# A change to a kernel

A Trainium2 kernel in raw Bass. Each change is traced through the code before it is run; then its result is given, and at the end why.

## The inputs

From the reference program:

~~~python
kernel_name = 'mk_gnn_ffn_d2_gnn_r32_2c0970'
~~~

The reference program's inputs, by name, type and shape:

~~~text
x: float32 [625, 512]
src: int32 [20625]
dst: int32 [20625]
node_vec1: float32 [625, 1]
L0_gnn_W1: float32 [512, 512]
L0_gnn_b1: float32 [512]
L0_gnn_W2: float32 [512, 512]
L0_gnn_b2: float32 [512]
L0_ffn_Wr: float32 [512, 8]
L0_ffn_br: float32 [8]
L0_ffn_W1: float32 [8, 512, 64]
L0_ffn_b1: float32 [8, 64]
L0_ffn_W2: float32 [8, 64, 512]
L0_ffn_b2: float32 [8, 512]
L1_gnn_f_w1: float32 [64, 16]
L1_gnn_f_b1: float32 [16]
L1_gnn_f_w2: float32 [16, 16]
L1_gnn_f_b2: float32 [16]
L1_gnn_s1_w: float32 [4, 16, 512]
L1_gnn_s1_b: float32 [4, 512]
L1_gnn_b1_w: float32 [4, 16, 512]
L1_gnn_b1_b: float32 [4, 512]
L1_gnn_wq: float32 [4, 512, 512]
L1_gnn_bq: float32 [4, 512]
L1_gnn_wk: float32 [4, 512, 512]
L1_gnn_bk: float32 [4, 512]
L1_gnn_wv: float32 [4, 512, 512]
L1_gnn_bv: float32 [4, 512]
L1_gnn_wo: float32 [4, 512, 512]
L1_gnn_bo: float32 [4, 512]
L1_gnn_s2_w: float32 [4, 16, 512]
L1_gnn_s2_b: float32 [4, 512]
L1_gnn_b2_w: float32 [4, 16, 512]
L1_gnn_b2_b: float32 [4, 512]
L1_gnn_m_w1: float32 [4, 512, 512]
L1_gnn_m_b1: float32 [4, 512]
L1_gnn_m_w2: float32 [4, 512, 512]
L1_gnn_m_b2: float32 [4, 512]
L1_ffn_Ws: float32 [512, 8]
L1_ffn_bs: float32 [8]
L1_ffn_W1: float32 [8, 512, 64]
L1_ffn_b1: float32 [8, 64]
L1_ffn_W2: float32 [8, 64, 512]
L1_ffn_b2: float32 [8, 512]
~~~

## The kernel

This version passes the check below. Parts that the changes do not touch are left out, as marked.

~~~python
from contextlib import ExitStack, contextmanager
import concourse.bass as bass
from concourse import mybir
F32 = mybir.dt.float32
F16 = mybir.dt.float16
I32 = mybir.dt.int32
U32 = mybir.dt.uint32
ALU = mybir.AluOpType
ACT = mybir.ActivationFunctionType
AX_X = mybir.AxisListType.X
WSCALE = 64.0
# ... lines 12 to 18 stand in the diff
TWO_PI_PARTS = (6.28125, 0.0019350051879882812, 3.019916050561733e-07)
INV_TWO_PI = 0.15915494309189535
ROUND_MAGIC = 12582912.0
PI_SAFE = 3.1415925
class Chain:
    def __init__(self, engine, sem):
        self.engine, self.sem, self.n = engine, sem, 0
    def __call__(self, ins):
        self.n += 1
        ins.then_inc(self.sem, 1)
        self.engine.wait_ge(self.sem, self.n)
def build(nc, A, out, taps=None, upto=99):
    x_in = A["x"]
    T, D = x_in.shape
    P = 125
    NT = T // P
    K = D // 128
    E = A["L0_ffn_Wr"].shape[2]
    DFF = D // E
    NL = A["mod"].shape[0]
    C = A["f_w2"].shape[0]
    H = 4
    DH = D // H
    SCORE = float(DH) ** -0.5
    NE = A["src"].shape[0]
    NCH = NE // P
# ... lines 45 to 57 stand in the diff
            "norm1 norm2 mod_mm1 mod_mm2 mod1 mod2 yt_mm1 yt_mm2 yt_hi1 yt_hi2 yt_lo1 yt_lo2 "
            "a_mm a_f a_hi a_lo b_mm b_f b_hi b_lo c_mm c_f c_hi c_lo "
# ... lines 60 to 66 stand in the diff
        nums = [s.num for s in S.values()]
        assert nums == list(range(nums[0], nums[0] + len(nums)))
        def clear_all():
            nc.all_engine_barrier(sems_to_clear=range(nums[0], nums[0] + len(nums)))
        def sb(name, shape, dt=F32):
            return ctx.enter_context(nc.sbuf_tensor(name, shape, dt))
        ps = ctx.enter_context(nc.psum_tensor("ps", [128, 8, 512], F32))
        def bank(b, p=128, n=512):
            return ps[0:p, b, 0:n]
        def pair(b, p, n):
            return ps[0:p, b:b + 2, :].rearrange("p b n -> p (b n)")[:, 0:n]
        def blocks(b, p):
            return pair(b, p, NT * 128).rearrange("p (t n) -> p t n", n=128)[:, :, 0:P]
        x = sb("x", [P, NT, D])
        xg = sb("xg", [P, NT, D])
        y = sb("y", [P, NT, D])
        stats = sb("stats", [P, NT, 16])
        ident = sb("ident", [128, 128])
        lnc = sb("lnc", [P, NT, T])
        stage = [sb(f"stage{i}", [128, K, D])[:, :, :] for i in range(3)]
        parts = sb("parts", [128, 6, 2, K, D], F16)
        w = [parts[:, i] for i in range(6)]
        bias_col = sb("bias_col", [128, 3, K])
        bias_row = sb("bias_row", [P, 3, D])
        a_T = sb("a_T", [128, 2, K, T], F16)
        b_T = sb("b_T", [128, 2, K, T], F16)
        fbuf = sb("fbuf", [128, 4, 375])
        cond = sb("cond", [81, T], F16)
        def row_stats(dve, chain, src, t):
            chain(nc.vector.bn_stats(stats[:, t, 2:8], src[:, t, :]))
            return nc.vector.bn_aggr(stats[:, t, 0:2], stats[:, t, 2:8])
        def inv_std(dve, chain, t0, t1, unit=1.0):
            V = nc.vector
            ve, r, q, h = (stats[:, t0:t1, i] for i in range(8, 12))
            chain(V.tensor_scalar(ve, stats[:, t0:t1, 1], EPS, None, ALU.add))
            chain(V.tensor_scalar(q.bitcast(I32), ve.bitcast(I32), 1, None, ALU.logical_shift_right))
            chain(V.tensor_scalar(r.bitcast(I32), q.bitcast(I32), -1.0, float(RSQRT_MAGIC), ALU.mult, ALU.add))
            f = 1.0
            for i in range(3):
                chain(V.tensor_tensor(q, r, r, ALU.mult))
                chain(V.tensor_tensor(q, q, ve, ALU.mult))
                if i < 2:
                    chain(V.scalar_tensor_tensor(r, q, 3 / f ** 2, r, ALU.subtract, ALU.mult))
                    f = -0.5 * f ** 3
            chain(V.tensor_scalar(h, q, -0.5 * unit * f ** 3, 1.5 * unit * f, ALU.mult, ALU.add))
            chain(V.tensor_tensor(r, r, h, ALU.mult))
        def norm(src, t, dst=None):
            return nc.vector.tensor_scalar((y if dst is None else dst)[:, t, :], src[:, t, :], stats[:, t, 0:1],
                                           stats[:, t, 9:10], ALU.subtract, ALU.mult)
        def cols(g):
            return slice(GROUPS[g][0] * P, (GROUPS[g][0] + GROUPS[g][1]) * P)
        def span(t):
            return slice(t * P, (t + 1) * P)
        def mat_to_T(dst, weights, act, m, g):
            n = len(PASSES) * K
            for i in range(n):
                (wp, ap), k = PASSES[i // K], i % K
                ins = nc.tensor.matmul(dst, weights[:, wp, k, m * 128:(m + 1) * 128], act[:, ap, k, cols(g)],
                                       start=i == 0, stop=i == n - 1)
            return ins
        def mat_to_rows(dst, weights, act, t, last=True):
            n = len(PASSES) * K
            for i in range(n):
                (ap, wp), k = PASSES[i // K], i % K
                ins = nc.tensor.matmul(dst, act[:, ap, k, span(t)], weights[:, wp, k, :],
                                       start=i == 0, stop=last and i == n - 1)
            return ins
        def load_w(eng, i, src, stg):
            eng.dma_start(stage[stg], src).then_inc(S[f"w_loaded{i}"], 16)
        def split_hi(i, stg):
            nc.scalar.wait_ge(S[f"w_loaded{i}"], 16)
            split_hi_now(i, stg)
        def split_hi_now(i, stg):
            nc.scalar.activation(w[i][:, 0], stage[stg], ACT.Copy, scale=WSCALE).then_inc(S[f"w_hi{i}"], 1)
        def split_lo(i, stg):
            nc.vector.wait_ge(S[f"w_hi{i}"], 1)
            nc.vector.scalar_tensor_tensor(w[i][:, 1], stage[stg], WSCALE, w[i][:, 0],
                                           ALU.mult, ALU.subtract).then_inc(S[f"w_lo{i}"], 1)
        graph = ExitStack()
        def gsb(name, shape, dt=F32):
            return graph.enter_context(nc.sbuf_tensor(name, shape, dt))
        idx_i = gsb("idx_i", [P, 2, NCH], I32)
        src_f = gsb("src_f", [P, NCH])
        dst_f = gsb("dst_f", [P, NCH])
        dst_hi = gsb("dst_hi", [P, NCH])
# ... lines 152 to 306 stand in the diff
            if slot_free is not None:
                act.wait_ge(*slot_free)
            f = fbuf[:, u % 4, 0:n]
            if bias is None:
                nc.scalar.activation(f, src, func, scale=scale).then_inc(S[s + "_f"], 1)
            else:
                nc.scalar.activation(f, src, func, scale=scale, bias=bias).then_inc(S[s + "_f"], 1)
            act.wait_ge(S[s + "_f"], u + 1)
            nc.scalar.activation(dst[:, 0, m, where], f, ACT.Copy).then_inc(S[s + "_hi"], 1)
        def low_T(dve, s, u, dst, m, where):
            n = where.stop - where.start
            dve.wait_ge(S[s + "_hi"], u + 1)
            nc.vector.tensor_tensor(dst[:, 1, m, where], fbuf[:, u % 4, 0:n], dst[:, 0, m, where],
                                    ALU.subtract).then_inc(S[s + "_lo"], 1)
        def tr_bank(b):
            return ps[:, b, 0:K * P].rearrange("p (k n) -> p k n", k=K)
        def transpose_rows(pe, b, src, sem):
            for k in range(K):
                ins = nc.tensor.transpose(ps[:, b, k * P:(k + 1) * P], src[:, k * 128:(k + 1) * 128],
                                          ident[0:P, 0:P])
            ins.then_inc(sem, 1)
        units8 = [(g, m) for g in range(2) for m in range(K)]
# ... lines 329 to 393 stand in the diff
                with nc.Block() as block:
                    @block.sync
                    def _(sp):
                        sp.dma_start(taps["x"].rearrange("(t p) d -> p t d", p=P), x[:, :, :]).then_inc(S["stored"], 16)
                        sp.dma_start(taps["xg"].rearrange("(t p) d -> p t d", p=P), (xg if which > 2 else x)[:, :, :]).then_inc(S["stored"], 16)
                        sp.wait_ge(S["stored"], 32)
                return True
            return False
        graph.close()
        if tap_x(1):
            return
        def experts(Wr, br, W1, b1, W2, b2, top, cap, i1, i2, last):
            moe = ExitStack()
            def msb(name, shape, dt=F32):
                return moe.enter_context(nc.sbuf_tensor(name + ("a" if cap else "b"), shape, dt))
            wr_f = msb("wr_f", [128, K, E])
            wr = msb("wr", [128, 2, K, E], F16)
            br_row = msb("br_row", [P, E])
            b2_f = msb("b2_f", [E, D])
            b2_p = msb("b2_p", [E, 2, D], F16)
            prob = msb("prob", [P, NT, E])
            hot = msb("hot", [P, 3, NT, E])
            top_v = msb("top_v", [P, NT, 8])
            top_i = msb("top_i", [P, NT, 8], U32)
            top_f = msb("top_f", [P, NT, 8])
            one = msb("one", [P, 8, NT])
            sent = msb("sent", [P, NT, E], F16)
            before = msb("before", [P, 2, P], F16)
            iota_e = msb("iota_e", [P, E], I32)
            iota_f = msb("iota_f", [P, E])
            wt = msb("wt", [E, 2, T], F16)
            hid = msb("hid", [P, 2, D])
            def each(v):
                return v.unsqueeze(2).to_broadcast([P, NT, E])
            with nc.Block() as block:
                @block.sync
                def _(sp):
# ... lines 431 to 433 left out
                    sp.dma_start(bias_row[:, 1, :], b1.partition_broadcast(P)).then_inc(
# ... lines 435 to 441 left out
                    if last:
                        for t in range(NT):
                            sp.wait_ge(S["res1"], t + 1)
                            sp.dma_start(out[span(t), :], x[:, t, :]).then_inc(S["stored"], 16)
                        sp.wait_ge(S["stored"], 16 * NT)
                @block.gpsimd
                def _(pool):
                    chain = Chain(pool, S["chain_pool"])
                    nc.gpsimd.iota(iota_e[:, :], [[1, E]], base=0, channel_multiplier=0).then_inc(S["const_made"], 1)
                    chain(nc.gpsimd.memset(before[:, :, :], 1.0))
                    nc.gpsimd.affine_select(out=before[:, 0, :], in_=before[:, 0, :], compare_op=ALU.is_gt,
                                            fill=0.0, base=0, pattern=[[1, P]], channel_multiplier=-1).then_inc(
                        S["const_made"], 1)
                @block.vector
                def _(dve):
# ... lines 457 to 461 left out
                    for t in range(NT):
                        norm(x, t).then_inc(S["norm1"], 1)
# ... lines 464 to 466 left out
                    V.tensor_tensor(wr[:, 1], wr_f[:, :, :], wr[:, 0], ALU.subtract).then_inc(S["small_lo"], 1)
                    chain(V.tensor_scalar(b2_f[:, :], b2_f[:, :], WSCALE, None, ALU.mult))
                    chain(V.tensor_copy(b2_p[:, 0, :], b2_f[:, :]))
                    V.tensor_tensor(b2_p[:, 1, :], b2_f[:, :], b2_p[:, 0, :], ALU.subtract).then_inc(S["small_lo"], 1)
# ... lines 471 to 473 left out
                    for t in range(NT):
                        dve.wait_ge(S["yt_hi1"], t + 1)
                        V.tensor_tensor(a_T[:, 1, :, span(t)], tr_bank(t % 2), a_T[:, 0, :, span(t)],
                                        ALU.subtract).then_inc(S["yt_lo1"], 1)
# ... lines 478 to 483 left out
                    V.tensor_tensor(prob[:, :, :], prob[:, :, :], each(one[:, 0, :]), ALU.subtract).then_inc(
# ... lines 485 to 493 left out
                    dve.wait_ge(S["const_made"], 2)
# ... lines 495 to 519 left out
                    V.nop().then_inc(S["pos_done"], 1)
                    for t in range(NT):
# ... lines 522 to 524 left out
                        V.scalar_tensor_tensor(hid[:, t % 2, :], bank(6 + t % 2, P), 1 / WSCALE, bias_row[:, 1, :],
                                               ALU.mult, ALU.add).then_inc(S["mod1"], 1)
# ... lines 527 to 535 left out
                    V.tensor_tensor(wt3[:, 1], wtp, wt3[:, 0], ALU.subtract).then_inc(S["wt_parts"], 1)
                    for t in range(NT):
                        dve.wait_ge(S["yt_hi2"], t + 1)
                        V.tensor_tensor(b_T[:, 1, :, span(t)], tr_bank(t % 2), b_T[:, 0, :, span(t)],
                                        ALU.subtract).then_inc(S["yt_lo2"], 1)
                    for t in range(NT):
                        dve.wait_ge(S["res1_mm"], t + 1)
                        V.scalar_tensor_tensor(x[:, t, :], bank(2 + t % 2, P), 1 / WSCALE, x[:, t, :],
                                               ALU.mult, ALU.add).then_inc(S["res1"], 1)
# ... lines 545 to 548 left out
                def _(act):
# ... lines 550 to 552 left out
                    for t in range(NT):
                        act.wait_ge(S["yt_mm1"], t + 1)
                        nc.scalar.activation(a_T[:, 0, :, span(t)], tr_bank(t % 2), ACT.Copy).then_inc(S["yt_hi1"], 1)
# ... lines 556 to 560 left out
                    for t in range(NT):
                        act.wait_ge(S["yt_mm2"], t + 1)
                        nc.scalar.activation(b_T[:, 0, :, span(t)], tr_bank(t % 2), ACT.Copy).then_inc(S["yt_hi2"], 1)
# ... lines 564 to 567 left out
                def _(pe):
                    for t in range(NT):
                        pe.wait_ge(S["norm1"], t + 1)
# ... lines 571 to 575 left out
                    for t in range(NT):
                        pe.wait_ge(S["yt_lo1"], t + 1)
                        for i in range(n):
                            (ap, wp), k = PASSES[i // K], i % K
                            ins = nc.tensor.matmul(ps[0:P, 4, t * E:(t + 1) * E], a_T[:, ap, k, span(t)],
# ... lines 581 to 586 left out
                    if cap:
                        pe.wait_ge(S["const_made"], 2)
                        pe.wait_ge(S["r_w"], 1)
                        for t in range(NT):
                            for s in range(t + 1):
                                ins = nc.tensor.matmul(ps[0:P, 5, t * E:(t + 1) * E],
# ... lines 593 to 599 left out
                    for t in range(NT):
                        ins = nc.tensor.transpose(blocks(4, E)[:, t, :], hot[:, 0, t, :], ident[0:P, 0:P])
# ... lines 602 to 610 left out
                    for t in range(NT):
# ... lines 612 to 615 left out
                        for i, (ap, wp) in enumerate(PASSES):
                            ins = nc.tensor.matmul(bank(2 + t % 2, P), wt[:, ap, span(t)], b2_p[:, wp, :],
# ... lines 618 to 626 left out
        def nsb(name, shape, dt=F32):
            return net.enter_context(nc.sbuf_tensor(name, shape, dt))
# ... lines 629 to 637 left out
        def mod_hi(act, half):
            own = slice(2 * half, 2 * half + 2)
            nc.scalar.activation(mod_p[:, own, :], mod_f[:, own, :], ACT.Copy, scale=WSCALE).then_inc(
                S[f"mod_hi{half}"], 1)
        def mod_lo(dve, half):
            own = slice(2 * half, 2 * half + 2)
# ... lines 644 to 665 left out
        def transposed(pe, t, i, j, b, b_free=0):
# ... lines 667 to 669 left out
            for k in range(K):
                nc.tensor.matmul(ps[:, b, k * P:(k + 1) * P], y[:, t, k * 128:(k + 1) * 128],
                                 ident[0:P, 0:P], is_transpose=True, start=k == 0, stop=False,
                                 skip_group_check=True)
            for k in range(K):
                ins = nc.tensor.matmul(ps[:, b, k * P:(k + 1) * P],
# ... lines 676 to 701 left out
        with nc.Block() as block:
            @block.sync
            def _(sp):
                for dst, src in ((noise, A["noise"].partition_broadcast(2 * NF)), (f_w1f[:, :], A["L1_gnn_f_w1"]),
                                 (f_w2f[:, :], A["f_w2"]), (f_b[:, :], A["f_b"]), (mod_f[:, :, :], A["mod"][0])):
                    sp.dma_start(dst, src).then_inc(S["small_loaded"], 16)
                for i, n in enumerate(("wo", "m_w1", "m_w2")):
                    load_w(sp, 3 + i, A["L1_gnn_" + n][0], i)
                load_biases(sp, 0)
                for i in range(3):
                    sp.wait_ge(S[f"w_loaded{3 + i}"], 16)
                sp.wait_ge(S["bias_loaded"], 64)
            @block.gpsimd
            def _(pool):
                nc.gpsimd.iota(freq_i, [[1, 1]], base=1, channel_multiplier=1).then_inc(S["const_made"], 1)
            @block.vector
            def _(dve):
# ... lines 719 to 736 left out
                V.tensor_scalar(phase, phase, PI_SAFE, -PI_SAFE, ALU.min, ALU.max).then_inc(S["e_a"], 1)
# ... lines 738 to 743 left out
                V.tensor_tensor(emb[:, 1, :], phase, emb[:, 0, :], ALU.subtract).then_inc(S["e_c"], 1)
# ... lines 745 to 749 left out
                V.tensor_tensor(e1[:, 1, :], e1_f, e1[:, 0, :], ALU.subtract).then_inc(S["e_c"], 1)
# ... lines 751 to 765 left out
            def _(act):
                act.wait_ge(S["e_a"], 1)
                nc.scalar.activation(phase, phase, ACT.Sin).then_inc(S["e_b"], 1)
                act.wait_ge(S["e_e"], 1)
                nc.scalar.activation(e1_f, pair(0, C, T), ACT.Silu, scale=1 / WSCALE, bias=f_b[0:C, 1:2]).then_inc(
                    S["e_d"], 1)
                act.wait_ge(S["e_e"], 2)
                nc.scalar.activation(cond_f, pair(2, 81, T), ACT.Identity, scale=1 / WSCALE,
                                     bias=f_b[:, 0:1]).then_inc(S["e_d"], 1)
                mod_hi(act, 0)
                for t in G0:
                    high_rows(act, t, t, 1, TR_BANK[t], a_T)
            @block.tensor
            def _(pe):
                pe.wait_ge(S["e_c"], 1)
                for a, b in halves:
                    for i, (wp, ep) in enumerate(PASSES):
                        ins = nc.tensor.matmul(pair(0, C, T)[:, a:b], f_w1[:, wp, :], emb[:, ep, a:b],
# ... lines 784 to 786 left out
                for a, b in halves:
                    for i, (wp, ep) in enumerate(PASSES):
                        ins = nc.tensor.matmul(pair(2, 81, T)[:, a:b], f_w2[:, wp, :], e1[:, ep, a:b],
# ... lines 790 to 818 left out
        with nc.Fori(0, NL) as layer:
            with nc.Block() as block:
                @block.sync
                def _(sp):
# ... lines 823 to 846 left out
                def _(pool):
                    for t in range(NT):
                        if t in G1:
                            pool.wait_ge(S["norm1"], t - G1.start + 1)
                        nc.gpsimd.tensor_tensor(xg[:, t, :], xg[:, t, :], bias_row[:, 1, :], ALU.add).then_inc(
                            S["resb1"], 1)
                    for t in range(NT):
                        pool.wait_ge(S["v_f"], t + 1)
                        pool.wait_ge(S["v_hi"], t + 1)
                        nc.gpsimd.tensor_tensor(v_p[:, 1, t, :], y[:, t, :], v_p[:, 0, t, :],
                                                ALU.subtract).then_inc(S["v_lo"], 1)
                    for t in range(NT):
                        pool.wait_ge(S["norm2"], t + 1)
                        nc.gpsimd.tensor_tensor(xg[:, t, :], xg[:, t, :], bias_row[:, 2, :], ALU.add).then_inc(
                            S["resb2"], 1)
                @block.tensor
                def _(pe):
                    def score(n):
# ... lines 865 to 868 left out
                        for a, b in halves:
                            for j, (qp, kp) in enumerate(PASSES):
                                ins = nc.tensor.matmul(pair(0, P, T)[:, a:b], q_T[:, qp, h, span(t)],
# ... lines 872 to 1145 left out
            def _(dve):
                for t in range(NT):
                    nc.vector.tensor_tensor(x[:, t, :], x[:, t, :], xg[:, t, :], ALU.add).then_inc(S["res1"], 1)
# ... lines 1149 to 1207 left out
~~~

## The check

Each version is built for the chip and then run in the instruction-level simulator with its race detector on. The run must end, and the outputs must be finite and agree with the reference within bounds. A version can fail by a data race, a semaphore race, a deadlock, NaN or inf, wrong values, a read of memory that it has not written, or a refusal by the build. The simulator fills memory that was never written with NaN and refuses most reads of bytes that still belong to an earlier tile.

## Change 1, to the kernel above

~~~diff
--- before.py
+++ after.py
@@ -12,7 +12,8 @@
 PSCALE = 1024.0
 PASSES = ((0, 0), (1, 0), (0, 1))
 DIGIT = 4096
-MASKED = -1.0e30
+MASK_UNIT = 1.0e28
+NO_EDGE = 1.0e-10
 FLOOR = -1.0e20
 RSQRT_MAGIC = 0x5F3759DF
 EPS = 1e-5
@@ -45,13 +46,16 @@
     assert T == NT * P and D == K * 128 and NE == NCH * P and E * DFF == D and DH == 128
     CAP = -(-5 * T * 2 // (4 * E))
     NF = A["L1_gnn_f_w1"].shape[0] // 2
-    HALF = (T + 1) // 2
+    HALF = -(-T // 4) * 2
     GROUPS = [(0, 3), (3, 2)]
-    UNROLL = 5
-    CHUNKS = [30] * 5 + [15]
-    assert sum(CHUNKS) == NCH and max(CHUNKS) * P < DIGIT and (max(CHUNKS) * P) * DIGIT < 2 ** 24
+    SLOTS = 15
+    GROUP = 2 * SLOTS
+    LOOPS = NCH // GROUP
+    REST = NCH - LOOPS * GROUP
+    assert 0 < REST <= GROUP and REST % SLOTS == 0 and GROUP * P < DIGIT and GROUP * P * DIGIT < 2 ** 24
     SEMS = ("x_loaded idx_loaded const_made chain_dve chain_act chain_pool onehot_ready onehot_used "
-            "count_mm count_copied count_split count_added count_done xn_parts "
+            "count_mm count_copied count_split count_added count_done adj_hi adj_lo xn_hi xn_lo "
+            "w_scaled ln_f ln_c "
             "w_loaded0 w_loaded1 w_loaded2 w_loaded3 w_loaded4 w_loaded5 "
             "w_hi0 w_hi1 w_hi2 w_hi3 w_hi4 w_hi5 w_lo0 w_lo1 w_lo2 w_lo3 w_lo4 w_lo5 "
             "small_loaded small_lo mod_hi0 mod_hi1 mod_lo0 mod_lo1 bias_loaded "
@@ -60,7 +64,7 @@
             "v_mm v_f v_hi v_lo o_mm o_f o_hi o_lo res1_mm res2_mm res1 res2 resb1 resb2 "
             "s_mm s_max s_exp s_inv s_prob0 s_prob1 pt_mm pt_hi pt_lo "
             "r_mm r_lg r_exp r_w wt_mm wt_parts pos_mm pos_done gm gelu_done hm_done "
-            "s_x e_a e_b e_c e_d e_e stored ln_c").split()
+            "s_x e_a e_b e_c e_d e_e stored").split()
     ctx = ExitStack()
     with ctx:
         S = {n: ctx.enter_context(nc.semaphore(n)) for n in SEMS}
@@ -152,155 +156,16 @@
         dst_w = gsb("dst_w", [P, NCH])
         iota_i = gsb("iota_i", [P, T], I32)
         iota = gsb("iota", [P, T], F16)
-        hot_s = gsb("hot_s", [P, UNROLL, T], F16)
-        hot_d = gsb("hot_d", [P, UNROLL, HALF], F16)
-        zeros = gsb("zeros", [P, 128], F16)
+        hot_s = gsb("hot_s", [P, SLOTS, T + 1], F16)
+        hot_d = gsb("hot_d", [P, SLOTS, HALF], F16)
+        ident_h = gsb("ident_h", [P, P], F16)
+        no_edge = gsb("no_edge", [P, 1])
         free_w = parts[:, 2:6].rearrange("p s h k n -> p (s h k n)").bitcast(I32)
-        copied = free_w[0:P, 0:2 * NT * HALF].rearrange("p (g t n) -> p g t n", g=2, t=NT)
+        copied = free_w[0:P, 0:NT * HALF].rearrange("p (t n) -> p t n", t=NT)
         count = free_w[0:P, 2 * K * D:2 * K * D + NT * 2 * HALF].rearrange("p (t n) -> p t n", t=NT)
-        cf = gsb("cf", [P, NT, T])
-        digits = gsb("digits", [P, 2, 2, HALF], I32)
+        digits = gsb("digits", [P, NT, 2, HALF], I32)
         adj = gsb("adj", [P, 2, NT, T], F16)
-        xn = gsb("xn", [P, 2, NT, D], F16)
-        with nc.Block() as block:
-            @block.sync
-            def _(sp):
-                sp.dma_start(idx_i[:, 0, :], A["src"].rearrange("(p c) -> p c", p=P)).then_inc(S["idx_loaded"], 16)
-                sp.dma_start(idx_i[:, 1, :], A["dst"].rearrange("(p c) -> p c", p=P)).then_inc(S["idx_loaded"], 16)
-                sp.dma_start(x[:, :, :], x_in.rearrange("(t p) d -> p t d", p=P)).then_inc(S["x_loaded"], 16)
-                for i, n in enumerate(("L0_gnn_W1", "L0_gnn_W2")):
-                    load_w(sp, i, A[n], i)
-            @block.gpsimd
-            def _(pool):
-                chain = Chain(pool, S["chain_pool"])
-                nc.gpsimd.iota(iota_i[:, :], [[1, T]], base=0, channel_multiplier=0).then_inc(S["const_made"], 1)
-                nc.gpsimd.memset(zeros[:, :], 0.0).then_inc(S["const_made"], 1)
-                chain(nc.gpsimd.memset(ident[:, :], 0.0))
-                nc.gpsimd.affine_select(out=ident[:, :], in_=ident[:, :], compare_op=ALU.not_equal, fill=1.0,
-                                        base=0, pattern=[[-1, 128]], channel_multiplier=1).then_inc(S["const_made"], 1)
-                chain(nc.gpsimd.memset(count[:, :, :], 0))
-                n = 0
-                for g in range(len(CHUNKS)):
-                    for t in range(NT):
-                        pool.wait_ge(S["count_split"], n + 1)
-                        for j in range(2):
-                            part = count[:, t, j * HALF:(j + 1) * HALF]
-                            ins = nc.gpsimd.tensor_tensor(part, part, digits[:, n % 2, j, :], ALU.add)
-                            if j == 0:
-                                chain(ins)
-                            else:
-                                ins.then_inc(S["count_added"], 1)
-                        n += 1
-            @block.scalar
-            def _(act):
-                for i in range(2):
-                    split_hi(i, i)
-                for g in range(len(CHUNKS)):
-                    for t in range(NT):
-                        act.wait_ge(S["count_mm"], g * NT + t + 1)
-                        if g >= 2:
-                            act.wait_ge(S["count_split"], (g - 2) * NT + t + 1)
-                        nc.scalar.activation(copied[:, g % 2, t, :], bank(t, P, HALF), ACT.Copy).then_inc(
-                            S["count_copied"], 1)
-                act.wait_ge(S["ln_c"], 1)
-                nc.scalar.activation(lnc[:, :, :], lnc[:, :, :], ACT.Ln).then_inc(S["ln_c"], 1)
-            @block.vector
-            def _(dve):
-                V = nc.vector
-                chain = Chain(dve, S["chain_dve"])
-                dve.wait_ge(S["idx_loaded"], 32)
-                V.tensor_copy(src_f[:, :], idx_i[:, 0, :])
-                chain(V.tensor_copy(dst_f[:, :], idx_i[:, 1, :]))
-                chain(V.tensor_scalar(dst_hi[:, :], dst_f[:, :], float(HALF), None, ALU.is_ge))
-                chain(V.tensor_scalar(dst_w[:, :], dst_hi[:, :], float(DIGIT - 1), 1.0, ALU.mult, ALU.add))
-                chain(V.scalar_tensor_tensor(dst_f[:, :], dst_hi[:, :], -float(HALF), dst_f[:, :],
-                                             ALU.mult, ALU.add))
-                dve.wait_ge(S["const_made"], 1)
-                chain(V.tensor_copy(iota[:, :], iota_i[:, :]))
-                def unpack(g):
-                    for t in range(NT):
-                        n = g * NT + t
-                        dve.wait_ge(S["count_copied"], n + 1)
-                        if n >= 2:
-                            dve.wait_ge(S["count_added"], n - 1)
-                        V.tensor_scalar(digits[:, n % 2, 0, :], copied[:, g % 2, t, :], DIGIT - 1, None,
-                                        ALU.bitwise_and)
-                        V.tensor_scalar(digits[:, n % 2, 1, :], copied[:, g % 2, t, :], DIGIT.bit_length() - 1,
-                                        None, ALU.logical_shift_right).then_inc(S["count_split"], 1)
-                first = 0
-                for g, n in enumerate(CHUNKS):
-                    with dve.Fori(0, n // UNROLL) as body:
-                        c0 = body * UNROLL + first
-                        for j in range(UNROLL):
-                            dve.wait_ge(S["onehot_used"], c0 + (j + 1))
-                            c = dve.snap(c0 + j)
-                            V.tensor_scalar(hot_s[:, j, :], iota[:, :], src_f[:, bass.ds(c, 1)], None, ALU.is_equal)
-                            V.tensor_scalar(hot_d[:, j, :], iota[:, 0:HALF], dst_f[:, bass.ds(c, 1)],
-                                            dst_w[:, bass.ds(c, 1)], ALU.is_equal, ALU.mult).then_inc(
-                                S["onehot_ready"], 1)
-                    first += n
-                    if g == 0:
-                        dve.wait_ge(S["x_loaded"], 16)
-                    if g < NT:
-                        chain(row_stats(dve, chain, x, g))
-                        inv_std(dve, chain, g, g + 1)
-                        chain(norm(x, g))
-                        chain(V.tensor_copy(xn[:, 0, g, :], y[:, g, :]))
-                        chain(V.tensor_tensor(xn[:, 1, g, :], y[:, g, :], xn[:, 0, g, :], ALU.subtract))
-                    if 1 <= g <= 2:
-                        split_lo(g - 1, g - 1)
-                    if g >= 1:
-                        unpack(g - 1)
-                unpack(len(CHUNKS) - 1)
-                dve.wait_ge(S["count_added"], len(CHUNKS) * NT)
-                for t in range(NT):
-                    chain(V.tensor_copy(cf[:, t, :], count[:, t, 0:T]))
-                    chain(V.tensor_scalar(lnc[:, t, :], cf[:, t, :], 1.0, None, ALU.max))
-                dve.wait_ge(S["const_made"], 3)
-                V.nop().then_inc(S["ln_c"], 1)
-                dve.wait_ge(S["ln_c"], 2)
-                for t in range(NT):
-                    chain(V.tensor_scalar(y[:, 0:2, :].rearrange("p a b -> p (a b)")[:, 0:T], cf[:, t, :], 0.0,
-                                          MASKED, ALU.is_equal, ALU.mult))
-                    chain(V.tensor_tensor(lnc[:, t, :], lnc[:, t, :],
-                                          y[:, 0:2, :].rearrange("p a b -> p (a b)")[:, 0:T], ALU.add))
-                    chain(V.tensor_tensor(cf[:, t, span(t)], cf[:, t, span(t)], ident[0:P, 0:P], ALU.add))
-                    chain(V.tensor_copy(adj[:, 0, t, :], cf[:, t, :]))
-                    chain(V.tensor_tensor(adj[:, 1, t, :], cf[:, t, :], adj[:, 0, t, :], ALU.subtract))
-            @block.tensor
-            def _(pe):
-                pe.wait_ge(S["const_made"], 2)
-                pe.sem_inc(S["onehot_used"], UNROLL)
-                def edge(t, start):
-                    return nc.tensor.matmul(bank(t, P, 2), zeros[:, 0:P], zeros[:, 0:2], start=start,
-                                            stop=not start, skip_group_check=True)
-                first = 0
-                for g, n in enumerate(CHUNKS):
-                    for t in range(NT):
-                        if g:
-                            pe.wait_ge(S["count_copied"], (g - 1) * NT + t + 1)
-                        edge(t, True)
-                    with pe.Fori(0, n // UNROLL) as body:
-                        c0 = body * UNROLL + first
-                        for j in range(UNROLL):
-                            pe.wait_ge(S["onehot_ready"], c0 + (j + 1))
-                            for t in range(NT):
-                                ins = nc.tensor.matmul(bank(t, P, HALF), hot_s[:, j, span(t)], hot_d[:, j, :],
-                                                       start=False, stop=False, skip_group_check=True)
-                            ins.then_inc(S["onehot_used"], 1)
-                    first += n
-                    for t in range(NT):
-                        edge(t, False).then_inc(S["count_mm"], 1)
-        clear_all()
-        if taps is not None and upto == 0:
-            with nc.Block() as block:
-                @block.sync
-                def _(sp):
-                    sp.dma_start(taps["cf"], cf[:, :, :]).then_inc(S["stored"], 16)
-                    sp.dma_start(taps["lnc"], lnc[:, :, :]).then_inc(S["stored"], 16)
-                    sp.wait_ge(S["stored"], 32)
-            graph.close()
-            return
+        xn = xg[:, :, :].rearrange("p t d -> p (t d)").bitcast(F16).rearrange("p (a t d) -> p a t d", a=2, t=NT)
         def evac_T(act, s, u, dst, src, m, where, func, scale=1.0, bias=None, slot_free=None):
             n = where.stop - where.start
             act.wait_ge(S[s + "_mm"], u + 1)
@@ -329,65 +194,208 @@
         with nc.Block() as block:
             @block.sync
             def _(sp):
-                sp.dma_start(bias_col[:, 0, :], A["L0_gnn_b1"]).then_inc(
-                    S["bias_loaded"], 16)
+                sp.dma_start(idx_i[:, 0, :], A["src"].rearrange("(p c) -> p c", p=P)).then_inc(S["idx_loaded"], 16)
+                sp.dma_start(idx_i[:, 1, :], A["dst"].rearrange("(p c) -> p c", p=P)).then_inc(S["idx_loaded"], 16)
+                sp.dma_start(x[:, :, :], x_in.rearrange("(t p) d -> p t d", p=P)).then_inc(S["x_loaded"], 16)
+                for i, n in enumerate(("L0_gnn_W1", "L0_gnn_W2")):
+                    load_w(sp, i, A[n], i)
+                sp.dma_start(bias_col[:, 0, :], A["L0_gnn_b1"]).then_inc(S["bias_loaded"], 16)
                 sp.dma_start(bias_row[:, 0, :], A["L0_gnn_b2"].partition_broadcast(P)).then_inc(
                     S["bias_loaded"], 16)
                 load_w(sp, 2, A["L0_ffn_W1"], 2)
+                sp.wait_ge(S["w_lo0"], 1)
                 load_w(sp, 3, A["L0_ffn_W2"], 0)
             @block.gpsimd
             def _(pool):
+                TT = nc.gpsimd.tensor_tensor
+                chain = Chain(pool, S["chain_pool"])
+                nc.gpsimd.iota(iota_i[:, :], [[1, T]], base=0, channel_multiplier=0).then_inc(S["const_made"], 1)
+                nc.gpsimd.memset(no_edge[:, :], NO_EDGE)
+                chain(nc.gpsimd.memset(ident[:, :], 0.0))
+                nc.gpsimd.affine_select(out=ident[:, :], in_=ident[:, :], compare_op=ALU.not_equal, fill=1.0,
+                                        base=0, pattern=[[-1, 128]], channel_multiplier=1).then_inc(S["const_made"], 1)
+                chain(nc.gpsimd.memset(count[:, :, :], 0))
+                pool.sem_inc(S["count_added"], NT)
+                for t in range(NT):
+                    pool.wait_ge(S["xn_hi"], t + 1)
+                    TT(xn[:, 1, t, :], y[:, t, :], xn[:, 0, t, :], ALU.subtract).then_inc(S["xn_lo"], 1)
+                for i in range(2):
+                    pool.wait_ge(S[f"w_hi{i}"], 1)
+                    TT(w[i][:, 1], stage[i], w[i][:, 0], ALU.subtract).then_inc(S[f"w_lo{i}"], 1)
+                with pool.Fori(0, LOOPS) as g:
+                    for t in range(NT):
+                        pool.wait_ge(S["count_split"], g * NT + (t + 1))
+                        TT(count[:, t, :], count[:, t, :], digits[:, t, :, :].rearrange("p a n -> p (a n)"),
+                           ALU.add).then_inc(S["count_added"], 1)
                 pool.wait_ge(S["bias_loaded"], 32)
                 for t in range(NT):
-                    nc.gpsimd.tensor_tensor(x[:, t, :], x[:, t, :], bias_row[:, 0, :], ALU.add).then_inc(
-                        S["resb1"], 1)
+                    TT(x[:, t, :], x[:, t, :], bias_row[:, 0, :], ALU.add).then_inc(S["resb1"], 1)
+            @block.scalar
+            def _(act):
+                A_ = nc.scalar.activation
+                def copy_counts(g, t, chunks):
+                    if t < NT - 1:
+                        act.wait_ge(S["count_mm"], g * (NT - 1) + (t + 1))
+                    else:
+                        act.wait_ge(S["onehot_used"], chunks + SLOTS)
+                    A_(copied[:, t, :], bank(t, P, HALF), ACT.Copy).then_inc(S["count_copied"], 1)
+                for t in range(NT):
+                    act.wait_ge(S["norm1"], t + 1)
+                    A_(xn[:, 0, t, :], y[:, t, :], ACT.Copy).then_inc(S["xn_hi"], 1)
+                for i in range(2):
+                    act.wait_ge(S[f"w_loaded{i}"], 16)
+                    A_(stage[i], stage[i], ACT.Copy, scale=WSCALE).then_inc(S["w_scaled"], 1)
+                    act.wait_ge(S["w_scaled"], i + 1)
+                    A_(w[i][:, 0], stage[i], ACT.Copy).then_inc(S[f"w_hi{i}"], 1)
+                for t in range(NT):
+                    copy_counts(0, t, GROUP)
+                with act.Fori(1, LOOPS) as g:
+                    for t in range(NT):
+                        act.wait_ge(S["count_split"], (g - 1) * NT + (t + 1))
+                        copy_counts(g, t, g * GROUP + GROUP)
+                for t in range(NT):
+                    act.wait_ge(S["count_split"], (LOOPS - 1) * NT + t + 1)
+                    copy_counts(LOOPS, t, NCH)
+                for t in range(NT):
+                    act.wait_ge(S["count_done"], t + 1)
+                    A_(adj[:, 0, t, :], count[:, t, 0:T], ACT.Copy).then_inc(S["adj_hi"], 1)
+                for u, (g, m) in enumerate(units8):
+                    act.wait_ge(S["a_mm"], u + 1)
+                    A_(a_T[:, 0, m, cols(g)], bank(u, 128, GROUPS[g][1] * P), ACT.Copy).then_inc(S["a_hi"], 1)
+                act.wait_ge(S["bias_loaded"], 32)
+                for u, (g, m) in enumerate(units8):
+                    evac_T(act, "b", u, b_T, bank(u, 128, GROUPS[g][1] * P), m, cols(g), ACT.Relu,
+                           scale=1 / WSCALE, bias=bias_col[:, 0, m:m + 1],
+                           slot_free=(S["b_lo"], u - 3) if u >= 4 else None)
+                split_hi(3, 0)
+                for t in range(NT):
+                    A_(lnc[:, t, :], count[:, t, 0:T], ACT.Ln, scale=2.0, bias=no_edge[:, :]).then_inc(S["ln_f"], 1)
+                split_hi(2, 2)
+            @block.vector
+            def _(dve):
+                V = nc.vector
+                chain = Chain(dve, S["chain_dve"])
+                dve.wait_ge(S["idx_loaded"], 32)
+                V.tensor_copy(src_f[:, :], idx_i[:, 0, :])
+                chain(V.tensor_copy(dst_f[:, :], idx_i[:, 1, :]))
+                chain(V.tensor_scalar(dst_hi[:, :], dst_f[:, :], float(HALF), None, ALU.is_ge))
+                chain(V.tensor_scalar(dst_w[:, :], dst_hi[:, :], float(DIGIT - 1), 1.0, ALU.mult, ALU.add))
+                chain(V.scalar_tensor_tensor(dst_f[:, :], dst_hi[:, :], -float(HALF), dst_f[:, :],
+                                             ALU.mult, ALU.add))
+                dve.wait_ge(S["const_made"], 1)
+                chain(V.tensor_copy(iota[:, :], iota_i[:, :]))
+                def one_hot(c, slot):
+                    dve.wait_ge(S["onehot_used"], c + 1)
+                    if not isinstance(c, int):
+                        c = dve.snap(c)
+                    V.tensor_scalar(hot_s[:, slot, 0:T], iota[:, :], src_f[:, bass.ds(c, 1)], None, ALU.is_equal)
+                    V.tensor_scalar(hot_d[:, slot, :], iota[:, 0:HALF], dst_f[:, bass.ds(c, 1)],
+                                    dst_w[:, bass.ds(c, 1)], ALU.is_equal, ALU.mult).then_inc(S["onehot_ready"], 1)
+                def unpack(g, t):
+                    dve.wait_ge(S["count_copied"], g * NT + (t + 1))
+                    dve.wait_ge(S["count_added"], g * NT + (t + 1))
+                    V.tensor_scalar(digits[:, t, 0, :], copied[:, t, :], DIGIT - 1, None, ALU.bitwise_and)
+                    return V.tensor_scalar(digits[:, t, 1, :], copied[:, t, :], DIGIT.bit_length() - 1,
+                                           None, ALU.logical_shift_right)
+                for c in range(GROUP):
+                    one_hot(c, c % SLOTS)
+                    t = (c - SLOTS + 2) // 2
+                    if c == SLOTS - 2:
+                        dve.wait_ge(S["x_loaded"], 16)
+                    if c >= SLOTS - 2 and c % 2 and t < NT:
+                        chain(row_stats(dve, chain, x, t))
+                inv_std(dve, chain, 0, NT)
+                for t in range(NT):
+                    norm(x, t).then_inc(S["norm1"], 1)
+                with dve.Fori(1, LOOPS) as g:
+                    for j in range(GROUP):
+                        one_hot(g * GROUP + j, j % SLOTS)
+                        if j % 6 == 5:
+                            unpack(g - 1, j // 6).then_inc(S["count_split"], 1)
+                for j in range(REST):
+                    one_hot(LOOPS * GROUP + j, j % SLOTS)
+                    if j % 3 == 2:
+                        unpack(LOOPS - 1, j // 3).then_inc(S["count_split"], 1)
+                dve.wait_ge(S["const_made"], 2)
+                V.tensor_copy(ident_h[:, :], ident[0:P, 0:P]).then_inc(S["const_made"], 1)
+                def low_counts(t):
+                    dve.wait_ge(S["adj_hi"], t + 1)
+                    V.tensor_tensor(adj[:, 1, t, :], count[:, t, 0:T], adj[:, 0, t, :], ALU.subtract).then_inc(
+                        S["adj_lo"], 1)
+                for t in range(NT):
+                    chain(unpack(LOOPS, t))
+                    V.tensor_tensor(count[:, t, :], count[:, t, :],
+                                    digits[:, t, :, :].rearrange("p a n -> p (a n)"), ALU.add).then_inc(
+                        S["count_done"], 1)
+                    if t:
+                        low_counts(t - 1)
+                low_counts(NT - 1)
+                for u, (g, m) in enumerate(units8):
+                    dve.wait_ge(S["a_hi"], u + 1)
+                    V.tensor_tensor(a_T[:, 1, m, cols(g)], bank(u, 128, GROUPS[g][1] * P), a_T[:, 0, m, cols(g)],
+                                    ALU.subtract).then_inc(S["a_lo"], 1)
+                for u, (g, m) in enumerate(units8):
+                    low_T(dve, "b", u, b_T, m, cols(g))
+                for t in range(NT):
+                    dve.wait_ge(S["res1_mm"], t + 1)
+                    dve.wait_ge(S["resb1"], t + 1)
+                    V.scalar_tensor_tensor(x[:, t, :], bank(t % 4, P), 1 / WSCALE, x[:, t, :],
+                                           ALU.mult, ALU.add).then_inc(S["res1"], 1)
+                    dve.wait_ge(S["ln_f"], t + 1)
+                    V.scalar_tensor_tensor(lnc[:, t, :], lnc[:, t, :], MASK_UNIT, lnc[:, t, :],
+                                           ALU.mult, ALU.min).then_inc(S["ln_c"], 1)
+                split_lo(3, 0)
+                split_lo(2, 2)
             @block.tensor
             def _(pe):
-                for u, (g, m) in enumerate(units8):
-                    if u >= 4:
-                        pe.wait_ge(S["a_f"], u - 3)
-                    n = len(PASSES) * NT
-                    dst = bank(u % 4, 128, GROUPS[g][1] * P)
-                    for i in range(n):
-                        (ap, wp), t = PASSES[i // NT], i % NT
-                        ins = nc.tensor.matmul(dst, xn[:, ap, t, m * 128:(m + 1) * 128], adj[:, wp, t, cols(g)],
-                                               start=i == 0, stop=i == n - 1)
-                    ins.then_inc(S["a_mm"], 1)
+                pe.sem_inc(S["onehot_used"], SLOTS)
+                def add_chunk(c, slot, first, last, g):
+                    pe.wait_ge(S["onehot_ready"], c + 1)
+                    for t in range(NT):
+                        if first and not isinstance(g, int) or first and g:
+                            pe.wait_ge(S["count_copied"], (g - 1) * NT + (t + 1))
+                        ins = nc.tensor.matmul(bank(t, P, HALF), hot_s[:, slot, span(t)], hot_d[:, slot, :],
+                                               start=first, stop=last)
+                        if last and t < NT - 1:
+                            ins.then_inc(S["count_mm"], 1)
+                    ins.then_inc(S["onehot_used"], 1)
+                for c in range(GROUP):
+                    add_chunk(c, c % SLOTS, c == 0, c == GROUP - 1, 0)
+                with pe.Fori(1, LOOPS) as g:
+                    for j in range(GROUP):
+                        add_chunk(g * GROUP + j, j % SLOTS, j == 0, j == GROUP - 1, g)
+                for j in range(REST):
+                    add_chunk(LOOPS * GROUP + j, j % SLOTS, j == 0, j == REST - 1, LOOPS)
+                pe.wait_ge(S["xn_lo"], NT)
+                pe.wait_ge(S["const_made"], 3)
+                pe.wait_ge(S["count_copied"], (LOOPS + 1) * NT)
+                for t in range(NT):
+                    pe.wait_ge(S["adj_lo"], t + 1)
+                    for u, (g, m) in enumerate(units8):
+                        first, n = GROUPS[g]
+                        for i, (ap, wp) in enumerate(PASSES):
+                            ins = nc.tensor.matmul(bank(u, 128, n * P), xn[:, ap, t, m * 128:(m + 1) * 128],
+                                                   adj[:, wp, t, cols(g)], start=t == 0 and i == 0,
+                                                   stop=t == NT - 1 and i == len(PASSES) - 1, skip_group_check=True)
+                            if i == 0 and first <= t < first + n:
+                                for own in range(2):
+                                    nc.tensor.matmul(ps[:, u, (t - first) * P:(t - first + 1) * P],
+                                                     xn[:, own, t, m * 128:(m + 1) * 128], ident_h[:, :],
+                                                     start=False, stop=False, skip_group_check=True)
+                        if t == NT - 1:
+                            ins.then_inc(S["a_mm"], 1)
+                pe.wait_ge(S["w_lo0"], 1)
                 for u, (g, m) in enumerate(units8):
                     pe.wait_ge(S["a_lo"], 4 * (g + 1))
-                    if u >= 4:
-                        pe.wait_ge(S["b_f"], u - 3)
-                    mat_to_T(bank(4 + u % 4, 128, GROUPS[g][1] * P), w[0], a_T, m, g).then_inc(S["b_mm"], 1)
+                    mat_to_T(bank(u, 128, GROUPS[g][1] * P), w[0], a_T, m, g).then_inc(S["b_mm"], 1)
+                pe.wait_ge(S["w_lo1"], 1)
                 for t in range(NT):
                     pe.wait_ge(S["b_lo"], 4 if t < 3 else 8)
+                    if t == 3:
+                        pe.wait_ge(S["b_f"], 4)
                     if t >= 4:
                         pe.wait_ge(S["res1"], t - 3)
                     mat_to_rows(bank(t % 4, P), w[1], b_T, t).then_inc(S["res1_mm"], 1)
-            @block.scalar
-            def _(act):
-                for u, (g, m) in enumerate(units8):
-                    evac_T(act, "a", u, a_T, bank(u % 4, 128, GROUPS[g][1] * P), m, cols(g), ACT.Copy,
-                           slot_free=(S["a_lo"], u - 3) if u >= 4 else None)
-                act.wait_ge(S["bias_loaded"], 32)
-                for u, (g, m) in enumerate(units8):
-                    evac_T(act, "b", u, b_T, bank(4 + u % 4, 128, GROUPS[g][1] * P), m, cols(g), ACT.Relu,
-                           scale=1 / WSCALE, bias=bias_col[:, 0, m:m + 1],
-                           slot_free=(S["b_lo"], u - 3) if u >= 4 else (S["a_lo"], u + 5))
-                split_hi(2, 2)
-                split_hi(3, 0)
-            @block.vector
-            def _(dve):
-                for u, (g, m) in enumerate(units8):
-                    low_T(dve, "a", u, a_T, m, cols(g))
-                for u, (g, m) in enumerate(units8):
-                    low_T(dve, "b", u, b_T, m, cols(g))
-                split_lo(2, 2)
-                split_lo(3, 0)
-                for t in range(NT):
-                    dve.wait_ge(S["res1_mm"], t + 1)
-                    dve.wait_ge(S["resb1"], t + 1)
-                    nc.vector.scalar_tensor_tensor(x[:, t, :], bank(t % 4, P), 1 / WSCALE, x[:, t, :],
-                                                   ALU.mult, ALU.add).then_inc(S["res1"], 1)
         clear_all()
         def tap_x(which):
             if taps is not None and upto == which:
~~~

### Trace

1. Hunks in order.
 - Constants: `MASKED` goes; `MASK_UNIT` and `NO_EDGE` come.
 - Sizes: `HALF`, `SLOTS`, `GROUP`, `LOOPS`, `REST` replace the chunk list.
 - Semaphores: `adj_hi adj_lo xn_hi xn_lo w_scaled ln_f` come, `xn_parts` goes, `ln_c` moves.
 - Buffers: `hot_s`, `hot_d`, `digits` grow. `ident_h` and `no_edge` are new. `cf`, `zeros` and a separate `xn` go, and `xn` becomes a view of `xg`. `copied` has one copy.
 - The counting block and its `clear_all` are merged into the GNN block. Banks 0 to 4 count, 0 to 7 hold the aggregation, then `b`, then the rows.

2. Sizes. T=625, NT=5, NCH=165 from the old chunk list. HALF = 157*2 = 314, GROUP=30, LOOPS=5, REST=15. 3750 < 4096, and 3750*4096 = 15,360,000 < 16,777,216. Destinations 314 to 624 map to 0 to 310. Both assertions hold.

3. Does SBUF hold it? Persistent bytes: three 10240, 320, 512, 12500, 24576, 49152, 48, 6144, two 10000, 6000, 1250 = 151222. Graph bytes: 1320 + 4*660 + 2500 + 1250 + 18780 + 9420 + 250 + 4 + 12560 + 12500 = 61224. The sum is 212446 against about 212,800, so about 350 remain. Rounding each tensor to 32 bytes adds 322, which leaves under 100. It fits on this sum, but reserved builder constants are not shown, so a small build risk stays.

4. Do the aliases overlap live data? `xn` needs 2*5*512*2 = 10240 bytes, exactly `xg`, and nothing printed uses `xg` in this block. `copied` is 1570 words, inside `w[2]` (2048 words). `count` begins at word 4096 and ends at 7236, in `w[4]` and `w[5]`. `split_hi(3, 0)` writes only `w[3]`. `split_hi(2, 2)` overwrites `copied`, but ACT has waited for `count_done` 5, after the last `unpack`.

5. Slot reuse. PE posts 15, and `one_hot` waits for `c + 1`. For c=0 to 14 this opens at once. c=15 needs 16, so chunk 0 is done and slot 0 is free. In the loop, g=1, j=0 is c=30 and needs 31, chunk 15 done, slot 0 again. The last, c=164, needs 165, chunk 149 done, the last user of slot 14. `onehot_used` rides on the matmul of t=4, and matmuls complete in program order.

6. Can ACT read a bank too early? For t<4, `count_mm` reaches `g*4 + t + 1` only at the last chunk of group g. For t=4 it waits 30+15=45 in group 0, 75 for g=1 and 180 at the end, each meaning all chunks done. PE's next first chunk waits for `(g-1)*5 + t + 1` in `count_copied` per bank before `start=True`. Reader and writer never meet in one bank.

7. Is there a cycle? At g=1, j=5, DVE waits for `count_copied` 1. PE has all 30 chunks of group 0, and ACT reaches the copy after `norm1` and the weight work, all posted before the loop. `unpack(0, 0)` also needs `count_added` 1, given by `pool.sem_inc(..., NT)`. For g=2, t=0 `count_added` must reach 6, given by pool's first add, which needs `count_split` 1 from g=1. One-hot j=15 needs chunk g*30, which needs `count_copied` of group g-1. ACT's copy of (g-1, 4) needs `count_split` `(g-2)*5+5`, posted at j=29 one group earlier. No wait points forward.

8. Totals. j%6==5 gives t=0..4 for four trips, 20; j%3==2 over 15 gives 5 more, 25 in `count_split`. Pool needs up to 25. `count_added` ends at 30, and the final `unpack(5, 4)` waits for 30. Pool rereading `count[t]` is ordered through `count_split`, itself behind `count_added`. The Pool barrier warning is thereby met; besides, each core rereads its own partitions.

9. `x` and `y`. `c` = 13, 15, 17, 19, 21 give t=0..4, with `x_loaded` awaited at 13. `inv_std` is chained to its end before `norm`. Pool's `x` update follows `xn_hi` 5, which follows all norms. `y` is never rewritten here.

10. Weights. ACT scales `stage[i]` in place, waits `w_scaled`, writes the high half. Pool subtracts after `w_hi`. The second load into `stage[0]` waits for `w_lo0`. Pool touches SBUF only.

11. `no_edge` has no increment of its own. Who orders it? It precedes the chained `memset` and the `affine_select` that posts `const_made` 2. DVE waits for 2 before any `count_done`, and ACT waits for `count_done` before `Ln`. Each Q7 core works through its instructions in turn and completion joins all eight, so the later completion covers it. `const_made` 3 comes only after DVE's wait for 2, so waits are unambiguous.

12. The self loop. `adj` no longer contains the identity. For t=0, g=0 the first matmul clears and overwrites 375 columns, then both `xn` halves go through `ident_h` into columns 0 to 124. For t=3, g=1 they land at columns 0 to 124 of banks 4 to 7, already started at t=0. At t=4 the increment is on the final pass, since the inner matmuls do not rebind `ins`. PE first waits for `count_copied` 30, `xn_lo` 5, `const_made` 3.

13. Later banks. ACT then DVE read bank u, the second after `a_hi`. `b` rewrites banks 0-3 after `a_lo` 4 and 4-7 after 8. Rows t=0..2 follow `b_lo` 4, t=3 has `b_f` 4 and t=4 `res1` 1. `fbuf` slots 0 to 3 are first used by `b`, and u>=4 waits for `b_lo` u-3.

14. Mask values. Count 0 gives ln(1e-10) = -23.03, times 1e28 = -2.3e29, below `FLOOR`, finite. Count c>=1 gives ln(2c) >= 0.69, and `min` keeps it. Every edge gains ln 2, which a normalised softmax cancels; the attention lines are left out, but their names (`s_max`, `s_exp`, `s_inv`) point that way. The factor 2 keeps c=1 clear of ln 1 = 0.

15. Low parts. `unpack(5, t)` is chained before DVE's add; values below a few thousand are exact in fp32. `low_counts` follows `adj_hi`. The aggregation's DVE subtract has one PSUM input and writes SBUF, legal.

16. Loop registers. Thirty `snap` calls per trip replace five. Whether the builder frees them is not shown, and the Trainium skill does not say.

17. Weighing. No race, cycle or wrong value follows from the printed lines. What remains is build space (under 100 bytes spare) and register use. The riskiest access is the reuse of `copied` and banks 0 to 4 between groups, closed by `act.wait_ge(S["count_split"], (g - 1) * NT + (t + 1))` and PE's `count_copied` wait. The forecast is a pass.

Verdict before the run: it passes the check (chance of passing: 80 in 100).

### Result

The version passed the check.

## Why change 1 passed

A near version failed with a semaphore race:

~~~text
SemaphoreRace: DVE (I-5414) waits for semaphore $107 onehot_used >= 31, which can be met by PE (I-1144) (incremented it to 31) and also by PE (I-1229) (incremented it to 45): on hardware the wait may pass after either.
~~~

From that version to this one:

~~~diff
--- before.py
+++ after.py
@@ -234,6 +234,9 @@
             def _(act):
                 A_ = nc.scalar.activation
-                def copy_counts(g, t):
-                    act.wait_ge(S["count_mm"], g * NT + (t + 1))
+                def copy_counts(g, t, chunks):
+                    if t < NT - 1:
+                        act.wait_ge(S["count_mm"], g * (NT - 1) + (t + 1))
+                    else:
+                        act.wait_ge(S["onehot_used"], chunks + SLOTS)
                     A_(copied[:, t, :], bank(t, P, HALF), ACT.Copy).then_inc(S["count_copied"], 1)
                 for t in range(NT):
@@ -246,12 +249,12 @@
                     A_(w[i][:, 0], stage[i], ACT.Copy).then_inc(S[f"w_hi{i}"], 1)
                 for t in range(NT):
-                    copy_counts(0, t)
+                    copy_counts(0, t, GROUP)
                 with act.Fori(1, LOOPS) as g:
                     for t in range(NT):
                         act.wait_ge(S["count_split"], (g - 1) * NT + (t + 1))
-                        copy_counts(g, t)
+                        copy_counts(g, t, g * GROUP + GROUP)
                 for t in range(NT):
                     act.wait_ge(S["count_split"], (LOOPS - 1) * NT + t + 1)
-                    copy_counts(LOOPS, t)
+                    copy_counts(LOOPS, t, NCH)
                 for t in range(NT):
                     act.wait_ge(S["count_done"], t + 1)
@@ -354,10 +357,7 @@
                         ins = nc.tensor.matmul(bank(t, P, HALF), hot_s[:, slot, span(t)], hot_d[:, slot, :],
                                                start=first, stop=last)
-                        if last:
+                        if last and t < NT - 1:
                             ins.then_inc(S["count_mm"], 1)
-                    if last:
-                        pe.sem_inc(S["onehot_used"], 1)
-                    else:
-                        ins.then_inc(S["onehot_used"], 1)
+                    ins.then_inc(S["onehot_used"], 1)
                 for c in range(GROUP):
                     add_chunk(c, c % SLOTS, c == 0, c == GROUP - 1, 0)
~~~

The likeliest place to break was reuse of the `hot_s`/`hot_d` slots, which rests on one counter, `onehot_used`. It starts at 15 through `pe.sem_inc(S["onehot_used"], SLOTS)`, and chunk c raises it to c + 16. `one_hot(30, 0)` waits for 31, meaning chunk 15 has finished reading slot 0.

In the near version the last chunk of a group used `pe.sem_inc(S["onehot_used"], 1)`. Chunk 29's increment makes 45, the value the message gives for I-1229; I-1144 at 31 is likely chunk 15's matmul. The deciding rule is in the Trainium skill's PSUM page and agrees with the message: a sequencer instruction waits only for dispatch of earlier matmuls, not their completion. Its increment could stand in for an unfinished chunk, so DVE might overwrite a slot still being read.

The passing version has `ins.then_inc(S["onehot_used"], 1)` on every chunk's t=4 matmul, and matmuls complete in program order. That matmul therefore no longer signals `count_mm`: `if last and t < NT - 1:` leaves four per group, and ACT waits for t=4 by `act.wait_ge(S["onehot_used"], chunks + SLOTS)`, giving 45, 75 and finally 180. The initial 15 is safe: the first matmul waits for `onehot_ready`, which itself needs that increment.

On a chip. No chip run of this version is shown, and a pass in the simulator leaves that open.

The trace in hindsight. The forecast was right. Step 5 decided it: "`onehot_used` rides on the matmul of t=4, and matmuls complete in program order", with step 6 checking ACT's 45, 75 and 180. It did not ask what a separate `sem_inc` would have done, which is the fault of the near version. Step 3's sum recounts to 212446 bytes, about 350 spare, under 100 after rounding. The pass settles its doubt about build space and step 16's about the `snap` registers. Step 14's cancelling of ln 2 rested on left-out attention lines; the value check supports it.

To carry over. When a PE counter guards buffer reuse, check that each increment after the first matmul is attached to a matmul, or that a separate `sem_inc` is ordered after the completion of the matmuls it stands for and, for each wait that does not count it, after that wait or after the increments that the wait counts; when one matmul would need two signals, recount every wait that is moved to the other semaphore.
